# A change to a kernel

A Trainium2 kernel in raw Bass. Each change is traced through the code before it is run; then its result is given, and at the end why.

## The inputs

The reference program's inputs, by name, type and shape:

~~~text
x: float32 [32, 32, 512]
ctx_1024: float32 [32, 257, 512]
mask_1x1xSxS2_bk0: bool [1, 1, 32, 257]
L0_xattn_Wq: float32 [512, 512]
L0_xattn_bq: float32 [512]
L0_xattn_Wk: float32 [512, 512]
L0_xattn_bk: float32 [512]
L0_xattn_Wv: float32 [512, 512]
L0_xattn_bv: float32 [512]
L0_attn_u: float32 [512, 16]
L0_attn_v: float32 [512, 16]
L0_attn_decay_logit: float32 [16]
L0_attn_alpha_logit: float32 [16]
L0_attn_k_base_gate_logit: float32 []
L0_attn_k_base_kernel: float32 [4]
L0_attn_proj_w: float32 [512, 512]
L0_attn_proj_b: float32 [512]
L0_attn_norm1_w: float32 [512]
L0_attn_norm2_w: float32 [512]
L0_attn_mlp_w1: float32 [512, 2048]
L0_attn_mlp_b1: float32 [2048]
L0_attn_mlp_w2: float32 [2048, 512]
L0_attn_mlp_b2: float32 [512]
L0_ffn_Wq: float32 [512, 512]
L0_ffn_Wk: float32 [512, 512]
L0_ffn_Wv: float32 [512, 512]
L0_ffn_Wo: float32 [512, 512]
L0_ffn_g1: float32 [512]
L0_ffn_b1: float32 [512]
L0_ffn_g2: float32 [512]
L0_ffn_b2: float32 [512]
L0_ffn_Wg: float32 [512, 8]
L0_ffn_W1: float32 [8, 512, 256]
L0_ffn_W2: float32 [8, 256, 512]
L1_xattn_wq: float32 [512, 512]
L1_xattn_wk: float32 [512, 512]
L1_xattn_wv: float32 [512, 512]
L1_xattn_wo_w: float32 [512, 512]
L1_xattn_wo_b: float32 [512]
L1_attn_Wq: float32 [512, 512]
L1_attn_bq: float32 [512]
L1_attn_Wk: float32 [512, 512]
L1_attn_bk: float32 [512]
L1_attn_Wv: float32 [512, 512]
L1_attn_bv: float32 [512]
L1_attn_Wo: float32 [512, 512]
L1_attn_bo: float32 [512]
L1_attn_J_attn: float32 [16, 32, 32]
L1_attn_lambda_attn: float32 []
L1_ffn_router_w: float32 [512, 8]
L1_ffn_w1: float32 [8, 512, 512]
L1_ffn_w2: float32 [8, 512, 512]
L1_ffn_shared_gate_up: float32 [512, 1024]
L1_ffn_shared_down: float32 [512, 512]
L1_ffn_shared_gate_w: float32 [512, 1]
~~~

## The kernel

This version passes the check below. Parts that the changes do not touch are left out, as marked.

~~~python
from contextlib import ExitStack
import itertools
import numpy as np
import concourse.bass as bass
from concourse import mybir
ALU = mybir.AluOpType
ACT = mybir.ActivationFunctionType
AX_X = mybir.AxisListType.X
F32 = mybir.dt.float32
F32R = mybir.dt.float32r
U8 = mybir.dt.uint8
U32 = mybir.dt.uint32
I32 = mybir.dt.int32
P = 128
D = 512
C = D // P
BATCH, SEQ = 32, 32
TOK = BATCH * SEQ
T = TOK // P
PB = P // SEQ
# ... lines 21 to 23 left out
KT = 2
HEADS, DK = 16, 32
HG = 4
R = 16
E = 8
# ... lines 29 to 31 left out
NVR = 2
NR = 2
NCL = (C - 1) * BATCH + P
# ... lines 35 to 52 left out
def constants():
    con = np.zeros((P, NCON), np.float32)
    j, i = np.meshgrid(np.arange(P), np.arange(P), indexing="ij")
    same = (j // SEQ) == (i // SEQ)
# ... lines 57 to 60 left out
    q, k = np.meshgrid(np.arange(P) % SEQ, np.arange(P) % SEQ, indexing="ij")
# ... lines 62 to 64 left out
    con[:, -1 - PB:-1] = (np.arange(P)[:, None] // SEQ) == np.arange(PB)
    con[:, -1] = np.arange(P) % SEQ
    return con
DIS = {"earlier": (0, P), "ones": (P, P), "full": (2 * P, T), "tile": (2 * P + T, NT)}
# ... lines 69 to 99 left out
class Jobs:
    def __init__(self):
        self.ready, self.bank, self.drain, self.frees, self.last, self.hi = {}, {}, {}, {}, {}, {}
        self.at, self.count, self.owner = 0, {"act": 0, "dve": 0}, [None] * 8
    def add(self, key, drain, banks=1, unit=None, split=False, at=None):
        self.at = self.at + -self.at % banks if at is None else at
        b = self.at % 8
        before = [self.owner[x] for x in range(b, b + banks) if self.owner[x] is not None]
        need = {}
        for k in before:
            eng, n = self.drain[k]
            need[eng] = max(need.get(eng, 0), n)
        self.frees[key] = need
        for x in range(b, b + banks):
            self.owner[x] = key
        self.at = (b + banks) % 8
        self.bank[key] = b
        self.ready[key] = len(self.ready) + 1
        self.count[drain] += 1
        self.drain[key] = (drain, self.count[drain])
        if split:
            assert drain == "dve"
            self.hi[key] = len(self.hi) + 1
        if unit is not None:
            self.last[unit] = self.ready[key]
def plan():
    J = Jobs()
# ... lines 127 to 178 left out
        for t in range(T):
            J.add((name, t), eng, split=name == "d")
    turn(lambda t: J.add(("pr", t), "dve", unit="1.proj"), "t3")
    for b in range(4):
        for g in range(G):
            for m in range(C):
                J.add(("h1", b, g, m), "dve", unit=f"1.w1.{b}", split=True)
        if b < 3:
            for t in range(T):
                J.add(("o1", b, t), "dve", unit=f"1.w2.{b}")
    turn(lambda t: J.add(("o1", 3, t), "dve", unit="1.w2.3"), "t4", lambda g: features(("q3",), "act", "2.q", g))
    features(("q3",), "act", "2.q", 1)
    for g in range(G):
        for m in range(C):
            J.add(("k3", g, m), "act", unit="2.k")
    dense = itertools.cycle(range(4, 8))
    J.add(("v3", 0), "act", unit="2.v", at=next(dense))
    for t in range(T + 3):
        if t < T:
            J.add(("s3", t), "act", banks=4, at=0)
        if t >= T:
            J.add(("h2", 0, 0, t - T + 1), "dve", unit="2.w1.0", split=True, at=next(dense))
        if 2 <= t < T + 2:
            J.add(("x3", t - 2), "dve", unit="2.o", at=next(dense))
        if 1 <= t < T + 1:
            J.add(("o3", t - 1), "dve", banks=4, split=True, at=0)
        if t + 1 < T:
            J.add(("v3", t + 1), "act", unit="2.v", at=next(dense))
        elif t == T - 1:
            J.add(("h2", 0, 0, 0), "dve", unit="2.w1.0", split=True, at=next(dense))
        if t >= 3:
            J.add(("t6", t - 3), "dve", split=True, at=next(dense))
    def moe(b, t):
        for e in range(2):
            J.add(("o2", b, t, e), "dve", unit=f"2.w2.{b}")
    for b in range(4):
        if b == 0:
            rows("grow")
        for g in range(0 if b else 1, G):
            features(("h2", b), "dve", f"2.w1.{b}", g, True)
        if b == 0:
            J.add(("g3",), "dve")
        if b < 3:
            for t in range(T):
                moe(b, t)
    turn(lambda t: moe(3, t), "t5", lambda g: features(("q4",), "act", "3.q", g))
    features(("q4",), "act", "3.q", 1)
    J.add(("kl",), "act")
    J.add(("vl",), "act")
    J.add(("klt",), "act")
    for b in range(BATCH + 1):
        if b < BATCH:
            J.add(("k4", b), "act", banks=2, unit="3.k", at=0)
            J.add(("v4", b, 0), "dve", unit="3.v", at=2)
        if b >= 1:
            J.add(("p4", b - 1), "act", banks=2, at=4)
# ... lines 235 to 243 stand in the diff
        for m in range(C):
            J.add(("k5", g, m), "act", unit="4.k")
    for g in range(G):
        for m in range(C):
            J.add(("qj", g, m), "act")
    dense = itertools.cycle(range(4, 8))
    J.add(("v5", 0), "dve", unit="4.v", at=next(dense))
    for t in range(T + 3):
        if 2 <= t < T + 2:
            J.add(("x5", t - 2), "dve", unit="4.o", at=next(dense))
        if t < T:
            J.add(("s5", t), "dve", banks=4, at=0)
        if 1 <= t < T + 1:
            J.add(("o5", t - 1), "dve", banks=4, split=True, at=0)
        if t + 1 < T:
            J.add(("v5", t + 1), "dve", unit="4.v", at=next(dense))
        if t >= T - 1:
            J.add(("sg", 0, t - T + 1), "act", unit="5.gate", at=next(dense))
        if 2 <= t < T + 2:
            J.add(("t8", t - 2), "dve", split=True, at=next(dense))
    rows("rrow")
    for m in range(C):
        J.add(("sg", 1, m), "act", unit="5.gate")
        if m == 0:
            J.add(("r6",), "dve")
        if m == 2:
            J.add(("pos",), "dve")
    for g in range(G):
        features(("su",), "dve", "5.up", g, True)
    for t in range(TG):
        J.add(("os", t), "dve", unit="5.down")
    J.add(("xt", 0), "dve", split=True)
    for i in range(NT + 1):
        if i < NT:
            J.add(("m1", i), "act", unit=f"6.w1.{i}")
        if i + 1 < NT:
            J.add(("xt", i + 1), "dve", split=True)
        if i >= 1:
            J.add(("m2", i - 1), "act", unit=f"6.w2.{i - 1}")
        if i < NT:
            J.add(("mt", i), "dve", split=True)
    for t in range(TG, T):
        J.add(("os", t), "dve", unit="5.down.again")
    return J
def build(nc, x, ctx, ctx_t, ctx_last, mask, units, vecs, rows, scalars, small, small2, jbd, con, dis, meta, xs_dram, yt_dram, meta_dram, vd_dram, out):
    J = plan()
    with ExitStack() as stack:
        def sb(name, shape, dt=F32):
            return stack.enter_context(nc.sbuf_tensor(name, shape, dt))
        def sem(name):
            return stack.enter_context(nc.semaphore(name))
        X = sb("X", [P, T, D])
        H = sb("H", [P, T, D])
        h_at = nc.sbuf_base - 4 * T * D
        pool_area = sb("pool_area", [P, 4 * 4096])
        area_at = nc.sbuf_base - 4 * 4 * 4096
# ... lines 300 to 316 left out
        CTh = nc.alloc_sbuf_tensor_at("CTh", [P, NC4, C, KT * P], F32R, offset=h_at)
        CTl = nc.alloc_sbuf_tensor_at("CTl", [P, NC4, C, KT * P], F32R, offset=h_at + 4 * NC4 * C * KT * P)
# ... lines 319 to 323 left out
        XN = sb("XN", [P, 2, D])
# ... lines 325 to 351 left out
        PS = stack.enter_context(nc.psum_tensor("PS", [P, 8, 512], F32))
# ... lines 353 to 386 left out
        ready = sem("ready")
        act_drained = sem("act_drained")
        dve_drained = sem("dve_drained")
# ... lines 390 to 415 left out
        high = sem("high")
# ... lines 417 to 431 left out
        vrow_in = [sem(f"vrow_in{i}") for i in range(NVR)]
# ... lines 433 to 460 left out
        for b in range(BATCH):
            soft["s4", b] = len(soft) + 1
# ... lines 463 to 476 left out
        def banks(key, n=1):
            b = J.bank[key]
            return PS[:, b, :] if n == 1 else PS[:, b:b + n, :]
        QK = A2
        KP = KEYS + 1
        ct_at = lambda base, at: base[:, at:at + C * KP].rearrange("p (c k) -> p c k", c=C)
        ck_at = lambda base, at: base[:, at:at + KT * D].rearrange("p (k d) -> p k d", k=KT)
# ... lines 484 to 489 left out
        CL = [Hf[0:PB, 3 * C * KP:3 * C * KP + D], pool_area[0:PB, free + C * KP + KT * D:free + C * KP + KT * D + D]]
        assert free + C * KP + (KT + 1) * D <= 4 * 4096
        CT += [ct_at(T1f, i * C * KP) for i in range(3)]
        CK += [ck_at(T1f, 3 * C * KP + i * KT * D) for i in range(4)]
        assert 3 * C * KP + 4 * KT * D <= 2 * 4096
# ... lines 495 to 502 left out
        def keys_of(b):
            return banks(("k4", b), 2).rearrange("p a (m k) -> p (a m) k", k=KT * P)
        o = 4096
        take = []
        for shape in ([(C, KEYS)] * 2 + [(KT, D)] * 2 + [(C, KT * P)] * NC4 + [(C, KEYS)] * 2 + [(KT, D)] * 2):
# ... lines 508 to 510 left out
        KTb, Vb, CT4, S4, PT4 = take[0:2], take[2:4], take[4:6], take[6:8], take[8:10]
        sc = SCP[:, :, :].rearrange("p a b -> p (a b)")
        key_bias = sc[:, 0:C * NSPL].rearrange("p (c n) -> p c n", c=C)[:, :, SPL["bk0"][0]]
        ctxl = sc[:, 0:C * BATCH].rearrange("p (c b) -> p c b", c=C)
        KL = sc[:, P:P + C * BATCH].rearrange("p (c b) -> p c b", c=C)
        KLR = S4[0].rearrange("p c k -> p (c k)")[:, 0:D]
        VL = sc[:, 512:1024]
        pl4 = sc[:, 1024:2048].rearrange("p (n d) -> p n d", n=2)
        vrow = XN
# ... lines 520 to 526 left out
        def tok(t):
            return slice(t * P, (t + 1) * P)
        def grp(g):
            return slice(g * 512, (g + 1) * 512)
# ... lines 531 to 551 left out
        def _(sp):
# ... lines 553 to 581 left out
            for j in range(PB):
                sp.dma_start(mk8[j * SEQ:(j + 1) * SEQ, :], mask).then_inc(const_in, 16)
# ... lines 584 to 597 left out
            def load_ck(i):
# ... lines 599 to 604 left out
                sp.dma_start(CK[i % NCK][:, 0:KT, :], ctx[i, 0:KT * P, :].rearrange("(k p) d -> p k d", p=P)).then_inc(ctx_in[i % NCK], 16)
            def load_cl(t):
                if t >= 2:
                    sp.wait_ge(ready, J.ready["u", t - 2])
                sp.dma_start(CL[t % 2], ctx[t * PB:(t + 1) * PB, KT * P, :]).then_inc(cl_in[t % 2], 16)
# ... lines 610 to 614 left out
            for i in range(CT_EARLY, BATCH + CT_EARLY + 3):
                if i < BATCH:
# ... lines 617 to 620 left out
                if 0 <= b < BATCH and b % PB == 0:
                    load_cl(b // PB)
                if 1 <= b < BATCH:
# ... lines 624 to 635 left out
            for b in range(BATCH):
                if b >= NC4:
                    sp.wait_ge(ct_split, b - NC4 + 2)
                sp.dma_start(CT4[b % NC4], ctx_t[b, :, :, 0:KT * P]).then_inc(ctx4_in[b % NC4], 16)
                if b == 1:
# ... lines 641 to 645 left out
                    for hl in range(HG):
                        sp.dma_start(vd_dram[:, hl, :].rearrange("b (h l d) -> b h l d", l=HG, d=DK)[:, :, hl, :],
                                     VL[0:BATCH, :].rearrange("b (h l d) -> b h l d", l=HG, d=DK)[:, :, hl, :]).then_inc(vd_in, 16)
                    sp.wait_ge(vd_in, 16 * HG)
                if b >= 1:
                    v = b - 1
                    if v >= NVR:
                        sp.wait_ge(ready, J.ready["o4", v - NVR])
                    sp.dma_start(vrow[0:HG, v % NVR, :], vd_dram[v]).then_inc(vrow_in[v % NVR], 16)
                if NC4 <= b < NC4 + NT:
                    sp.dma_start(xs_dram[b - NC4], Z).then_inc(zeroed, 16)
            v = BATCH - 1
            sp.wait_ge(ready, J.ready["o4", v - NVR])
            sp.dma_start(vrow[0:HG, v % NVR, :], vd_dram[v]).then_inc(vrow_in[v % NVR], 16)
# ... lines 660 to 685 left out
        def _(pe):
            def wait_banks(key):
                for eng, n in J.frees[key].items():
                    pe.wait_ge(drained[eng], n)
# ... lines 690 to 693 left out
            def split_product(out_, a, b, first, last):
                nc.tensor.matmul(out_, a[0], b[0], start=first, stop=False)
                nc.tensor.matmul(out_, a[0], b[1], start=False, stop=False)
                return nc.tensor.matmul(out_, a[1], b[0], start=False, stop=last)
            def cut(pair, *at):
                return pair[0][at], pair[1][at]
# ... lines 700 to 707 left out
            def feature_major(name, w, src, g, ms=range(C)):
                for m in ms:
                    wait_banks(name + (g, m))
                    for c in range(C):
                        mm = split_product(banks(name + (g, m)), cut(w, slice(None), c, slice(m * P, (m + 1) * P)),
                                           cut(src, slice(None), c, grp(g)), c == 0, c == C - 1)
                    mm.then_inc(ready, 1)
            def token_major(key, w, src, t, chunks=range(C)):
                wait_banks(key)
                for c in chunks:
                    mm = split_product(banks(key), cut(src, slice(None), c, tok(t)), cut(w, slice(None), c, slice(None)),
                                       c == chunks[0], c == chunks[-1])
                mm.then_inc(ready, 1)
            def turn(product, name, first=None, xn=xn):
# ... lines 722 to 725 left out
                for t in range(T - LAG, T):
                    if t == T - TAIL and first is not None:
                        wait((name, TG - 1))
                        first()
                    transpose_tile(name, t, xn, XNB[name])
                wait((name, T - 1))
            def per_token_rows(key, src, name):
                a, n = SPL[name]
                for g in range(G):
                    wait_banks((key, g))
                    for c in range(C):
                        mm = split_product(banks((key, g)), cut((smh, sml_low), slice(None), slice(c * NSPL + a, c * NSPL + a + P)),
                                           cut(src, slice(None), c, grp(g)), c == 0, c == C - 1)
                    mm.then_inc(ready, 1)
            def per_token(key, rows_key, n):
                wait((rows_key, G - 1))
# ... lines 742 to 748 left out
            def wait(key):
                pe.wait_ge(*after(key))
# ... lines 751 to 757 left out
            bk = banks(("wr",), 2)
            for i, b in enumerate((key_bias, v_("bq0"))):
                for c in range(C):
                    mm = nc.tensor.matmul(bk[0:1, i, :], b[:, c:c + 1], W[:, i, c, :], start=(c == 0), stop=(c == C - 1))
            mm.then_inc(ready, 1)
            wq, wk = wait_unit("0.wq"), wait_unit("0.wk")
            for m in range(C):
                wait_banks(("M", m))
                for c in range(C):
                    mm = split_product(banks(("M", m)), cut(wq, slice(None), c, slice(m * P, (m + 1) * P)),
                                       cut(wk, slice(None), c, slice(None)), c == 0, c == C - 1)
                mm.then_inc(ready, 1)
            wait(("wr",))
            wait_banks(("wc",))
            bk = banks(("wc",))
            for n in range(2 * C):
                nc.tensor.transpose(bk[:, n:n + 1], bias_rows[:, n * P:(n + 1) * P], ident[0:1, 0:1])
            nc.tensor.matmul(bk[:, 2 * C:3 * C], ones, both_biases, start=True, stop=True).then_inc(ready, 1)
            for t in range(TG, T):
                transpose_tile("t1", t, xn, XNB["t1"])
            wait(("M", C - 1))
            w = Mh, Ml
            feature_major(("qk",), w, T1, 0)
            wait(("t1", T - 1))
# ... lines 782 to 786 left out
            def values_up(v):
                wait(("u", v))
# ... lines 789 to 792 left out
            for t in range(T + 1):
                if t < T:
                    wait(("qk", t // TG, C - 1))
                    wait_banks(("s", t))
                    for j in range(PB):
                        b = t * PB + j
                        pe.wait_ge(ctx_t_in[b % NCT], 16 * (b // NCT + 1))
                        for c in range(C):
                            mm = nc.tensor.matmul(banks(("s", t))[j * SEQ:(j + 1) * SEQ, 0:KEYS],
                                                  QK[:, c, b * SEQ:(b + 1) * SEQ], CT[b % NCT][:, c, 0:KEYS],
                                                  start=(c == 0), stop=(c == C - 1))
                        mm.then_inc(s_batch if j < PB - 1 else ready, 1)
                if t >= 1:
# ... lines 806 to 808 left out
                    bk = banks(("pt", v))
                    for k in range(KT):
                        nc.tensor.transpose(bk[:, k * P:(k + 1) * P], P1[:, v % 2, k * P:(k + 1) * P], ident)
                    pe.wait_ge(ownlast, v + 1)
                    nc.tensor.transpose(bk[0:PB, KT * P:(KT + 1) * P], PL[:, v % 2, :], ident).then_inc(ready, 1)
                    wait(("pt", v))
                    wait_banks(("u", v))
                    bk = banks(("u", v))
                    for j in range(PB):
                        b = v * PB + j
                        pe.wait_ge(ctx_in[b % NCK], 16 * (b // NCK + 1))
                        for k in range(KT):
                            mm = nc.tensor.matmul(bk[j * SEQ:(j + 1) * SEQ, :], PT1[:, v % 2, k * P + j * SEQ:k * P + (j + 1) * SEQ],
                                                  CK[b % NCK][:, k, :], start=(k == 0), stop=(k == KT - 1), skip_group_check=True)
# ... lines 823 to 825 left out
                    nc.tensor.matmul(bk, PT1[0:PB, v % 2, KT * P:(KT + 1) * P], CL[v % 2], start=False, stop=True,
                                     skip_group_check=True).then_inc(ready, 1)
# ... lines 828 to 840 left out
            def rank_products(t):
                wait(("t2", t))
# ... lines 843 to 851 left out
            for t in range(T):
                wait(("ut", t))
# ... lines 854 to 866 left out
            for t in range(T):
                wait(("kq", t))
# ... lines 869 to 871 left out
            for t in range(T):
                wait(("A", t))
# ... lines 874 to 880 left out
            def project(t):
                wait(("d", t))
                token_major(("pr", t), wp, B1, t)
            turn(project, "t3")
            for b in range(4):
# ... lines 886 to 889 left out
                def mlp_out(t):
                    wait(("h1", b, t // TG, C - 1))
# ... lines 892 to 895 left out
            def self_scores(name, t, pairs, midway=None):
                wait_banks((name, t))
                bk = banks((name, t), 4)
                for hb in range(C):
                    if hb == C // 2 and midway is not None:
                        midway()
                    for hl in range(HG):
                        hs = slice(hl * DK, (hl + 1) * DK)
                        for j in range(PB):
                            js = slice(j * SEQ, (j + 1) * SEQ)
                            ts = slice(t * P + j * SEQ, t * P + (j + 1) * SEQ)
                            for i, (a, k) in enumerate(pairs):
                                a_ = a[hs, hb, ts] if len(a.shape) == 3 else a[hs, hb, t, js]
                                mm = nc.tensor.matmul(bk[js, hl, hb * SEQ:(hb + 1) * SEQ], a_, k[hs, hb, ts],
                                                      start=(i == 0), stop=(i == len(pairs) - 1))
                mm.then_inc(ready, 1)
            def self_values(name, t, V, PTs):
                wait_banks((name, t))
                bk = banks((name, t), 4)
                for hb in range(C):
                    for j in range(PB):
                        js = slice(j * SEQ, (j + 1) * SEQ)
                        for hl in range(HG):
                            h, ps = hb * HG + hl, hl * C + hb
                            mm = nc.tensor.matmul(bk[hl * DK:(hl + 1) * DK, j, hb * SEQ:(hb + 1) * SEQ], V[js, t, h * DK:(h + 1) * DK],
                                                  PTs[js, ps * SEQ:(ps + 1) * SEQ], start=True, stop=True)
# ... lines 922 to 925 left out
            for g in range(G):
                feature_major(("k3",), w, T1, g)
            w = wait_unit("2.v")
            token_major(("v3", 0), w, T1, 0)
            wait(("v3", 0))
            wo3 = wait_unit("2.o")
            for t in range(T + 3):
                if t < T:
                    self_scores("s3", t, [(A0, A1)])
                if t >= T:
                    feature_major(("h2", 0), w1, T1, 0, [t - T + 1])
                if 2 <= t < T + 2:
                    wait(("o3", t - 2))
                    token_major(("x3", t - 2), wo3, T1, t - 2)
                if 1 <= t < T + 1:
                    pe.wait_ge(prob_ready, prob["s3", t - 1])
                    wait(("v3", t - 1))
                    self_values("o3", t - 1, A2t, SCP[:, 2 + (t - 1) % 2, :])
                if t + 1 < T:
                    token_major(("v3", t + 1), w, T1, t + 1)
                if t == T - 1:
                    w1 = wait_unit("2.w1.0")
                    wait(("t6", TG - 1))
                    feature_major(("h2", 0), w1, T1, 0, [0])
                if t >= 3:
                    transpose_tile("t6", t - 3, xn, XNB["t6"])
            wait(("t6", T - 1))
            for b in range(4):
                if b == 0:
                    per_token_rows("grow", T1, "wg")
                w = wait_unit(f"2.w1.{b}")
                for g in range(0 if b else 1, G):
                    feature_major(("h2", b), w, T1, g)
                if b == 0:
                    per_token("g3", "grow", E)
                w2 = wait_unit(f"2.w2.{b}")
                def experts_out(t):
                    wait(("h2", b, t // TG, C - 1))
                    for e in range(2):
                        token_major(("o2", b, t, e), w2, B1, t, chunks=[2 * e, 2 * e + 1])
                if b < 3:
                    for t in range(T):
                        experts_out(t)
            turn(experts_out, "t5", lambda: feature_major(("q4",), wait_unit("3.q"), T1, 0))
            feature_major(("q4",), wait_unit("3.q"), T1, 1)
            wk = wait_unit("3.k")
            pe.wait_ge(ct_split, 1)
            cl = (clh, cll)
            wv = wait_unit("3.v")
            for key, w in ((("kl",), wk), (("vl",), wv)):
                wait_banks(key)
                for c in range(C):
                    mm = split_product(banks(key), cut(cl, slice(None), slice(c * BATCH, c * BATCH + P)),
                                       cut(w, slice(None), c, slice(None)), c == 0, c == C - 1)
                mm.then_inc(ready, 1)
            wait(("kl",))
            wait_banks(("klt",))
# ... lines 983 to 993 stand in the diff
                    pe.wait_ge(ct_split, b + 2)
                    ct = CTh[:, b % NC4, :, :], CTl[:, b % NC4, :, :]
                    wait_banks(("k4", b))
                    bk = keys_of(b)
                    for m in range(C):
                        for c in range(C):
                            mm = split_product(bk[:, m, :], cut(wk, slice(None), c, slice(m * P, (m + 1) * P)),
                                               cut(ct, slice(None), c, slice(None)), c == 0, c == C - 1)
                    mm.then_inc(ready, 1)
                    context_values(b, ct, 0)
                if b >= 1:
                    v = b - 1
                    pe.wait_ge(prob_ready, prob["s4", v])
                    wait_banks(("p4", v))
                    bk = banks(("p4", v), 2)
                    for k in range(KT):
                        for hl in range(HG):
                            mm = nc.tensor.transpose(bk[:, k, hl * P:(hl + 1) * P], S4[v % 2][:, hl, k * P:(k + 1) * P], ident)
                    mm.then_inc(ready, 1)
                    wait_banks(("l4", v))
# ... lines 1014 to 1020 stand in the diff
                    for hb in range(C):
                        for hl in range(HG):
# ... lines 1023 to 1046 stand in the diff
            turn(lambda t: token_major(("x4", t), wo4, T1, t), "t7", lambda: feature_major(("q5",), wait_unit("4.q"), T1, 0))
            feature_major(("q5",), wait_unit("4.q"), T1, 1)
            w = wait_unit("4.k")
            for g in range(G):
                feature_major(("k5",), w, T1, g)
            wait(("k5", G - 1, C - 1))
            for g in range(G):
                for m in range(C):
                    wait_banks(("qj", g, m))
                    nc.tensor.matmul(banks(("qj", g, m)), jb[:, m, :], A2[:, m, grp(g)], start=True, stop=True).then_inc(ready, 1)
            w = wait_unit("4.v")
            token_major(("v5", 0), w, T1, 0)
            wait(("qj", G - 1, C - 1))
            wo5 = wait_unit("4.o")
            def values_part(t, chunks):
                if chunks[0] == 0:
                    wait_banks(("v5", t))
                for c in chunks:
                    mm = split_product(banks(("v5", t)), cut(T1, slice(None), c, tok(t)), cut(w, slice(None), c, slice(None)),
                                       c == 0, c == C - 1)
                if chunks[-1] == C - 1:
                    mm.then_inc(ready, 1)
            def output(t):
                if 0 <= t < T:
                    wait(("o5", t))
                    token_major(("x5", t), wo5, T1, t)
            for t in range(T + 3):
                if t < T:
                    self_scores("s5", t, [(A0, A1), (QJ, A3)], lambda: output(t - 2))
                else:
                    output(t - 2)
                if t + 1 < T:
                    values_part(t + 1, range(0, C // 2))
                if 1 <= t < T + 1:
                    pe.wait_ge(prob_ready, prob["s5", t - 1])
                    wait(("v5", t - 1))
                    self_values("o5", t - 1, A2t, SCP[:, 2 + (t - 1) % 2, :])
                if t + 1 < T:
                    values_part(t + 1, range(C // 2, C))
                if t == T - 1:
                    w1 = wait_unit("5.gate")
                    wait(("t8", TG - 1))
                if t >= T - 1:
                    feature_major(("sg",), w1, T1, 0, [t - T + 1])
                if 2 <= t < T + 2:
                    transpose_tile("t8", t - 2, lambda t: H[:, t, :], XNB["t8"])
            wait(("t8", T - 1))
            per_token_rows("rrow", T1, "router")
            w = wait_unit("5.gate")
            feature_major(("sg",), w, T1, 1, [0])
            per_token("r6", "rrow", E + 1)
            feature_major(("sg",), w, T1, 1, [1, 2])
            pe.wait_ge(sel_ready, 1)
            pe.wait_ge(dis_in, 16)
            wait_banks(("pos",))
            at = banks(("pos",))[:, 0:T * E]
            n_of = banks(("pos",))[:, T * E:T * E + E]
            sel = tiny[:, 5, :]
            nc.tensor.matmul(at, d_("earlier"), sel, start=True, stop=False)
            for t in range(T - 1):
                nc.tensor.matmul(at[:, (t + 1) * E:].rearrange("p (t e) -> p t e", e=E), d_("ones"),
# ... lines 1108 to 1115 left out
            def shared_out(unit, tokens):
                w = wait_unit(unit)
                for t in tokens:
                    wait(("su", t // TG, C - 1))
# ... lines 1120 to 1126 left out
            def tile_product(key, unit, pair, i):
                w = wait_unit(unit)
                wait_banks(key)
                for c in range(C):
                    mm = split_product(banks(key), cut(pair, slice(None), i % 2, slice(c * P, (c + 1) * P)),
                                       cut(w, slice(None), c, slice(None)), c == 0, c == C - 1)
# ... lines 1133 to 1137 left out
            for i in range(NT + 1):
                if i < NT:
                    wait(("xt", i))
# ... lines 1141 to 1143 left out
                if i >= 1:
                    wait(("mt", i - 1))
                    tile_product(("m2", i - 1), f"6.w2.{i - 1}", (HTh, HTl), i - 1)
                if i < NT:
                    wait(("m1", i))
# ... lines 1149 to 1151 left out
        def _(act):
# ... lines 1153 to 1243 left out
            for t in range(T + 1):
# ... lines 1245 to 1248 left out
                if t >= 1:
                    v = t - 1
                    act.wait_ge(ready, J.ready["pt", v])
                    step(nc.scalar.copy(PT1[:, v % 2, 0:KT * P], banks(("pt", v))[:, 0:KT * P]))
                    nc.scalar.copy(PT1[0:PB, v % 2, KT * P:], banks(("pt", v))[0:PB, KT * P:(KT + 1) * P]).then_inc(act_drained, 1)
# ... lines 1254 to 1293 left out
            for t in range(T + 3):
                if t == T - 1:
                    next_after("2.v")
                if t < T:
# ... lines 1298 to 1300 left out
                    bk = banks(("s3", t), 4)
                    nc.scalar.activation(SCP[:, t % 2, :].rearrange("p (l n) -> p l n", l=HG), bk[:, :, 0:P], ACT.Copy,
                                         scale=float(DK) ** -0.5).then_inc(act_drained, 1)
# ... lines 1304 to 1328 left out
            drain_features(("q4",), A0, scale=float(DK) ** -0.5, groups=[0])
# ... lines 1330 to 1332 left out
            drain_features(("q4",), A0, scale=float(DK) ** -0.5, groups=[1])
# ... lines 1334 to 1337 left out
            nc.scalar.copy(KLR[0:BATCH, :], banks(("kl",))[0:BATCH, :]).then_inc(act_drained, 1)
            def high_context(b):
                act.wait_ge(ctx4_in[b % NC4], 16 * (b // NC4 + 1))
                if b >= NC4:
                    act.wait_ge(ready, J.ready["v4", b - NC4, 1])
# ... lines 1343 to 1345 left out
            nc.scalar.copy(VL[0:BATCH, :], banks(("vl",))[0:BATCH, :]).then_inc(act_drained, 1)
            act.wait_ge(ready, J.ready["klt",])
            nc.scalar.copy(KL, banks(("klt",))[:, 0:C * BATCH].rearrange("p (c b) -> p c b", c=C)).then_inc(act_drained, 1)
            act.wait_ge(act_drained, J.drain["klt",][1])
            for b in range(BATCH + 1):
                if b + 1 < BATCH:
                    high_context(b + 1)
                if b < BATCH:
                    act.wait_ge(ready, J.ready["k4", b])
                    step(nc.scalar.copy(KTb[b % 2][:, :, KT * P], KL[:, :, b]))
                    nc.scalar.copy(KTb[b % 2][:, :, 0:KT * P], keys_of(b)).then_inc(act_drained, 1)
                if b == BATCH - 1:
                    next_after("3.k")
                if b == BATCH:
                    next_after("3.v")
                if b >= 1:
                    v = b - 1
                    act.wait_ge(ready, J.ready["p4", v])
                    nc.scalar.copy(PT4[v % 2], banks(("p4", v), 2)).then_inc(act_drained, 1)
                    act.wait_ge(ready, J.ready["l4", v])
                    nc.scalar.copy(pl4[0:HG, v % 2, 0:P], banks(("l4", v))[0:HG, 0:P]).then_inc(act_drained, 1)
                    act.wait_ge(ready, J.ready["o4", v])
                    nc.scalar.copy(T1h[:, :, v * SEQ:(v + 1) * SEQ], banks(("o4", v))[:, 0:P].rearrange("p (h q) -> p h q", h=C)).then_inc(high, 1)
                if b < BATCH:
                    act.wait_ge(bias_ready, soft["s4", b])
                    for hb in range(C):
                        ins = nc.scalar.activation(S4[b % 2][:, hb, :], S4[b % 2][:, hb, :], ACT.Exp, bias=tiny[:, 7 + b % 2, hb:hb + 1],
                                                   accum_out=tiny[:, 9 + b % 2, hb:hb + 1])
                        if hb == C - 1:
# ... lines 1375 to 1512 left out
        def _(dve):
# ... lines 1514 to 1578 left out
            def low(key, pair, at, src=None, bias=None):
                dve.wait_ge(high, J.hi[key])
                hi, lo = pair[0][at], pair[1][at]
# ... lines 1582 to 1588 left out
            A_ = slice(None)
# ... lines 1590 to 1663 left out
            nc.vector.tensor_scalar(tiny[:, 11, 0:1], s_("lam"), float(DK) ** 0.5, None, ALU.mult).then_inc(setup_ready, 1)
# ... lines 1665 to 1667 left out
            for t in range(T):
# ... lines 1669 to 1677 left out
                nc.vector.tensor_scalar(PL[:, t % 2, :], con_("row_of"), P1[:, t % 2, KT * P:KEYS], None, ALU.mult).then_inc(ownlast, 1)
# ... lines 1679 to 1696 left out
            def low_tmp(key, pair, at, i):
                low(key, pair, at, SCP[:, i % NTMP, :])
# ... lines 1699 to 1742 left out
            def softmax_begin(SC):
                s3 = SC.rearrange("p (h k) -> p h k", k=SEQ)
                link(nc.vector.reduce_max(tiny[:, 1, 0:HEADS], s3, AX_X))
                nc.vector.tensor_tensor(s3, s3, bc(tiny[:, 1, 0:HEADS].unsqueeze(2), P, HEADS, SEQ), ALU.subtract).then_inc(bias_ready, 1)
            def softmax_end(name, t, SC, PTs):
                s3 = SC.rearrange("p (h k) -> p h k", k=SEQ)
# ... lines 1749 to 1751 left out
                link(nc.vector.tensor_tensor(s3, s3, bc(tiny[:, 1, 32:48].unsqueeze(2), P, HEADS, SEQ), ALU.mult))
# ... lines 1753 to 1759 left out
            for b in range(BATCH):
                exps["s4", b] = len(exps) + 2
# ... lines 1762 to 1817 left out
                link(nc.vector.tensor_tensor(rank_in[:, 1, :, :], rank_in[:, 1, :, :], bc(con_("before").unsqueeze(1), P, T, E * E), ALU.mult))
# ... lines 1819 to 1823 left out
                    nc.vector.tensor_scalar(sel, sel, 1.5, None, ALU.is_lt).then_inc(sel_ready, 1)
                    dve.wait_ge(sel_ready, 1)
                dve.wait_ge(exp_ready, exps[name])
                if not renorm:
                    link(nc.vector.reduce_sum(tiny[:, 1, 8:16], X6, AX_X))
                link(nc.vector.tensor_tensor(X6, X6, sel, ALU.mult))
                if renorm:
                    link(nc.vector.reduce_sum(tiny[:, 1, 8:16], X6, AX_X))
                link(nc.vector.reciprocal(tiny[:, 1, 16:24], tiny[:, 1, 8:16]))
                link(nc.vector.tensor_tensor(cw[:, :, 0:E], X6, bc(tiny[:, 1, 16:24].unsqueeze(2), P, T, E), ALU.mult))
            def weighted(key, t, e):
                dve.wait_ge(ready, J.ready[key])
                nc.vector.scalar_tensor_tensor(X[:, t, :], banks(key), cw[:, t, e:e + 1], X[:, t, :],
                                               ALU.mult, ALU.add).then_inc(dve_drained, 1)
            def experts_drain(b, t):
                for e in range(2):
                    if e == 1:
                        dve.wait_ge(dve_drained, J.drain["o2", b, t, 0][1])
                    weighted(("o2", b, t, e), t, 2 * b + e)
                return "o2", b, t, 1
            for b in range(4):
                for g in range(0 if b else 1, G):
                    low_relu(b, g)
                next_after(f"2.w1.{b}")
                if b == 0:
                    route("g3", E, True)
                if b == 3:
                    break
                for t in range(T):
                    if b == 0:
                        link(nc.vector.tensor_tensor(X[:, t, :], X[:, t, :], H[:, t, :], ALU.add))
                    else:
                        dve.wait_ge(dve_drained, J.drain["o2", b - 1, t, 1][1])
                    experts_drain(b, t)
                next_after(f"2.w2.{b}")
            turn(lambda t: experts_drain(3, t), "n5", "t5", X, lambda t: low_transposes("t5", t))
            next_after("2.w2.3")
            dve.wait_ge(ct_high, 1)
            nc.vector.tensor_tensor(cll[:, :], sc[:, 0:NCL], clh[:, :].bitcast(F32), ALU.subtract).then_inc(ct_split, 1)
            next_after("3.q")
            def low_context(b):
                dve.wait_ge(ct_high, b + 2)
                nc.vector.tensor_tensor(CTl[:, b % NC4, :, :], CT4[b % NC4], CTh[:, b % NC4, :, :].bitcast(F32),
                                        ALU.subtract).then_inc(ct_split, 1)
            def o4_drain(v):
                dve.wait_ge(high, J.hi["o4", v])
                qs = slice(v * SEQ, (v + 1) * SEQ)
                nc.vector.tensor_tensor(T1l[:, :, qs], banks(("o4", v))[:, 0:P].rearrange("p (h q) -> p h q", h=C),
                                        T1h[:, :, qs].bitcast(F32), ALU.subtract).then_inc(dve_drained, 1)
            low_context(0)
            for b in range(BATCH):
                if b + 1 < BATCH:
                    low_context(b + 1)
                S = S4[b % 2]
                for k in range(KT):
                    dve.wait_ge(ready, J.ready["v4", b, k])
                    nc.vector.tensor_copy(Vb[b % 2][:, k, :], banks(("v4", b, k))).then_inc(dve_drained, 1)
                if b == BATCH - 1:
                    next_after("3.k")
                dve.wait_ge(ready, J.ready["s4", b])
                nc.vector.tensor_tensor(S, banks(("s4", b), 4)[:, :, 0:KEYS], bc(mk[:, :].unsqueeze(1), P, C, KEYS), ALU.mult).then_inc(dve_drained, 1)
                dve.wait_ge(dve_drained, J.drain["s4", b][1])
                link(nc.vector.tensor_tensor(S, S, bc(nm[:, :].unsqueeze(1), P, C, KEYS), ALU.add))
                link(nc.vector.reduce_max(tiny[:, 1, 0:C], S, AX_X))
                nc.vector.tensor_scalar(tiny[:, 7 + b % 2, 0:C], tiny[:, 1, 0:C], -1.0, None, ALU.mult).then_inc(bias_ready, 1)
                if b >= 1:
                    o4_drain(b - 1)
                dve.wait_ge(exp_ready, exps["s4", b])
                link(nc.vector.reciprocal(tiny[:, 1, 8:8 + C], tiny[:, 9 + b % 2, 0:C]))
                nc.vector.tensor_tensor(S, S, bc(tiny[:, 1, 8:8 + C].unsqueeze(2), P, C, KEYS), ALU.mult).then_inc(prob_ready, 1)
            next_after("3.v")
            o4_drain(BATCH - 1)
            def out4_drain(t):
                residual(("x4", t), X, "wo_b")
                return "x4", t
            turn(out4_drain, "n7", "t7", X, lambda t: low_transposes("t7", t))
            next_after("3.o")
            next_after("4.q")
            next_after("4.k")
            bias = row_bias("bv5")
            def drain_values(t):
                dve.wait_ge(ready, J.ready["v5", t])
                nc.vector.tensor_tensor(A2t[:, t, :], banks(("v5", t)), bias, ALU.add).then_inc(dve_drained, 1)
            def scores_drain(t):
                dve.wait_ge(ready, J.ready["s5", t])
                bk = banks(("s5", t), 4)
                nc.vector.scalar_tensor_tensor(SCP[:, t % 2, :].rearrange("p (l n) -> p l n", l=HG), bk[:, :, 0:P], float(DK) ** -0.5,
                                               bc(con_("causal").unsqueeze(1), P, HG, P), ALU.mult, ALU.add).then_inc(dve_drained, 1)
                dve.wait_ge(dve_drained, J.drain["s5", t][1])
                fence()
            drain_values(0)
            for t in range(T + 4):
                if 2 <= t < T + 2:
                    residual(("x5", t - 2), X, "bo5")
                    dve.wait_ge(dve_drained, J.drain["x5", t - 2][1])
                    stats(X, t - 2)
                    base("n8", t - 2)
                if t < T:
                    scores_drain(t)
                    softmax_begin(SCP[:, t % 2, :])
                if 2 <= t < T + 2:
                    norm("n8", "t8", X, t - 2)
                if 1 <= t < T + 1:
                    low_values("o5", t - 1)
                if t == T - 1:
                    next_after("4.v")
                if t + 1 < T:
                    drain_values(t + 1)
                if t < T:
                    softmax_end("s5", t, SCP[:, t % 2, :], SCP[:, 2 + t % 2, :])
                if 2 <= t < T + 2:
                    low_transposes("t8", t - 2)
            next_after("4.o")
            route("r6", E + 1, False)
            te = lambda row: tiny[:, row, :].rearrange("p (t e) -> p t e", e=E)
            sel, place, over, one = te(5), te(2), te(3), te(7)
            tiles, first_tile, end_tile = (tiny[:, 4, i * E:(i + 1) * E] for i in range(3))
            last_slot, both, first_slot = (tiny[:, 8, i * T:(i + 1) * T] for i in range(3))
            part_of, cell = tiny[:, 9, 0:TOP * T], tiny[:, 10, 0:TOP * T]
            slot_w = [tiny[:, 13, k * T:(k + 1) * T] for k in range(TOP)]
            dve.wait_ge(dis_in, 16)
            dve.wait_ge(ready, J.ready["pos",])
            at = banks(("pos",))[:, 0:T * E].rearrange("p (t e) -> p t e", e=E)
            n_of = banks(("pos",))[:, T * E:T * E + E]
            link(nc.vector.tensor_tensor(over, bc(n_of.unsqueeze(2), P, E, T), bc(d_("full").unsqueeze(1), P, E, T), ALU.is_gt))
            link(nc.vector.reduce_sum(tiles, over, AX_X))
            link(nc.vector.tensor_tensor(over, bc(tiles.unsqueeze(1), P, E, E),
                                         con_("before").rearrange("p (e f) -> p e f", f=E), ALU.mult))
            link(nc.vector.reduce_sum(first_tile, over, AX_X))
            nc.vector.scalar_tensor_tensor(place, bc(first_tile.unsqueeze(1), P, T, E), float(P), at,
# ... lines 1954 to 2030 left out
def kernel(**inp):
# ... lines 2032 to 2061 left out
    for h in range(HEADS):
        a = (h % HG) * DK
        jbd[a:a + DK, h // HG, a:a + DK] = A["L1_attn_J_attn"][h]
    ctx = A["ctx_1024"]
    arrays = {
        "x_dram": np.ascontiguousarray(A["x"].reshape(T, P, D)),
        "ctx_dram": np.ascontiguousarray(ctx),
        "ctx_t_dram": np.pad(ctx.transpose(0, 2, 1).reshape(BATCH, C, P, KEYS).transpose(0, 2, 1, 3), ((0, 0), (0, 0), (0, 0), (0, 1))),
        "ctx_last_dram": np.ascontiguousarray(ctx[:, KEYS - 1, :].reshape(BATCH, C, P).transpose(2, 1, 0)),
        "mask_dram": np.ascontiguousarray(A["mask_1x1xSxS2_bk0"].reshape(SEQ, KEYS)),
# ... lines 2072 to 2078 left out
    for name, shape, dt in (("xs_dram", (NT, P, D), F32), ("yt_dram", (TOP * TOK + NT * P, D), F32), ("meta_dram", (P, NT * 2), U32), ("vd_dram", (BATCH, HG, D), F32)):
# ... lines 2080 to 2083 left out
    return r.results[0]["out_dram"].reshape(BATCH, SEQ, D)
~~~

## The check

Each version is built for the chip and then run in the instruction-level simulator with its race detector on. The run must end, and the outputs must be finite and agree with the reference within bounds. A version can fail by a data race, a semaphore race, a deadlock, NaN or inf, wrong values, a read of memory that it has not written, or a refusal by the build. The simulator fills memory that was never written with NaN and refuses most reads of bytes that still belong to an earlier tile.

## Change 1, to the kernel above

~~~diff
--- before.py
+++ after.py
@@ -235,9 +235,10 @@
             J.add(("l4", b - 1), "act", at=6)
         if b < BATCH:
             J.add(("v4", b, 1), "dve", unit="3.v", at=3)
-            J.add(("s4", b), "dve", banks=4, at=4)
         if b >= 1:
             J.add(("o4", b - 1), "dve", split=True, at=2)
+        if b < BATCH:
+            J.add(("s4", b), "dve", banks=4, at=4)
     turn(lambda t: J.add(("x4", t), "dve", unit="3.o"), "t7", lambda g: features(("q5",), "act", "4.q", g))
     features(("q5",), "act", "4.q", 1)
     for g in range(G):
@@ -983,11 +984,34 @@
             for m in range(C):
                 mm = nc.tensor.transpose(banks(("klt",))[:, m * BATCH:(m + 1) * BATCH], KLR[0:BATCH, m * P:(m + 1) * P], ident[0:BATCH, 0:BATCH])
             mm.then_inc(ready, 1)
-            def context_values(b, ct, k):
-                wait_banks(("v4", b, k))
-                for c in range(C):
+            def context_values(b, ct, k, chunks=range(C)):
+                if chunks[0] == 0:
+                    wait_banks(("v4", b, k))
+                for c in chunks:
                     mm = split_product(banks(("v4", b, k)), cut(ct, slice(None), c, slice(k * P, (k + 1) * P)),
                                        cut(wv, slice(None), c, slice(None)), c == 0, c == C - 1)
+                if chunks[-1] == C - 1:
+                    mm.then_inc(ready, 1)
+            def attention_begin(v):
+                wait(("p4", v))
+                wait(("v4", v, 1))
+                wait_banks(("o4", v))
+            def attention_group(v, hb):
+                bk = banks(("o4", v))
+                for k in range(KT):
+                    for hl in range(HG):
+                        out_ = bk[hl * DK:(hl + 1) * DK, hb * SEQ:(hb + 1) * SEQ]
+                        hs = slice((hb * HG + hl) * DK, (hb * HG + hl + 1) * DK)
+                        ps = slice((hl * C + hb) * SEQ, (hl * C + hb + 1) * SEQ)
+                        nc.tensor.matmul(out_, Vb[v % 2][:, k, hs], PT4[v % 2][:, k, ps], start=(k == 0 and hb == 0), stop=False,
+                                         skip_group_check=True)
+            def attention_end(v):
+                wait(("l4", v))
+                pe.wait_ge(vrow_in[v % NVR], 16 * (v // NVR + 1))
+                bk = banks(("o4", v))
+                for hb in range(C):
+                    mm = nc.tensor.matmul(bk[:, hb * SEQ:(hb + 1) * SEQ], vrow[0:HG, v % NVR, hb * P:(hb + 1) * P],
+                                          pl4[0:HG, v % 2, hb * SEQ:(hb + 1) * SEQ], start=False, stop=True, skip_group_check=True)
                 mm.then_inc(ready, 1)
             for b in range(BATCH + 1):
                 if b < BATCH:
@@ -1014,7 +1038,21 @@
                     bk = banks(("l4", v))
                     nc.tensor.transpose(bk[0:HG, 0:P], S4[v % 2][:, :, KT * P], ident).then_inc(ready, 1)
                 if b < BATCH:
-                    context_values(b, ct, 1)
+                    context_values(b, ct, 1, [0, 1])
+                if b >= 1:
+                    attention_begin(v)
+                    attention_group(v, 0)
+                if b < BATCH:
+                    context_values(b, ct, 1, [2])
+                if b >= 1:
+                    attention_group(v, 1)
+                if b < BATCH:
+                    context_values(b, ct, 1, [3])
+                if b >= 1:
+                    attention_group(v, 2)
+                    attention_group(v, 3)
+                    attention_end(v)
+                if b < BATCH:
                     wait(("k4", b))
                     wait_banks(("s4", b))
                     bk = banks(("s4", b), 4)
@@ -1023,24 +1061,6 @@
                             hs = slice(hl * DK, (hl + 1) * DK)
                             mm = nc.tensor.matmul(bk[hb * SEQ:(hb + 1) * SEQ, hl, 0:KEYS], A0[hs, hb, b * SEQ:(b + 1) * SEQ],
                                                   KTb[b % 2][hs, hb, :], start=True, stop=True)
-                    mm.then_inc(ready, 1)
-                if b >= 1:
-                    wait(("l4", v))
-                    wait(("v4", v, 1))
-                    pe.wait_ge(vrow_in[v % NVR], 16 * (v // NVR + 1))
-                    wait_banks(("o4", v))
-                    bk = banks(("o4", v))
-                    for hb in range(C):
-                        for k in range(KT):
-                            for hl in range(HG):
-                                out_ = bk[hl * DK:(hl + 1) * DK, hb * SEQ:(hb + 1) * SEQ]
-                                hs = slice((hb * HG + hl) * DK, (hb * HG + hl + 1) * DK)
-                                ps = slice((hl * C + hb) * SEQ, (hl * C + hb + 1) * SEQ)
-                                nc.tensor.matmul(out_, Vb[v % 2][:, k, hs], PT4[v % 2][:, k, ps], start=(k == 0 and hb == 0), stop=False,
-                                                 skip_group_check=True)
-                    for hb in range(C):
-                        mm = nc.tensor.matmul(bk[:, hb * SEQ:(hb + 1) * SEQ], vrow[0:HG, v % NVR, hb * P:(hb + 1) * P],
-                                              pl4[0:HG, v % 2, hb * SEQ:(hb + 1) * SEQ], start=False, stop=True, skip_group_check=True)
                     mm.then_inc(ready, 1)
             wo4 = wait_unit("3.o")
             wait(("o4", BATCH - 1))
~~~

### Trace

1. Hunks in order.
- Hunk 1, `plan()`: the job `("s4", b)` (banks 4-7, drained by dve) moves behind `("o4", b - 1)` (bank 2, dve, split). This alters `ready`, `drain` and possibly `frees` numbers.
- Hunk 2, PE: `context_values` takes `chunks`. The new `attention_begin`, `attention_group` and `attention_end` write `banks(("o4", v))` from Vb, PT4, vrow and pl4.
- Hunk 3, PE: the second half of `v4` (bank 3) is cut into chunks [0,1], [2], [3], with attention groups between them. The `s4` products come after all of that.
- Hunk 4, PE: the old attention block behind `s4` is removed, with its waits on l4, v4, vrow_in and the banks of o4. No DVE, ACT or SP line changes.

2. Bank owners under the new plan. Take trip b=1. k4(1) takes banks 0-1, v4(1,0) bank 2, p4(0) banks 4-5, l4(0) bank 6, v4(1,1) bank 3, o4(0) bank 2, s4(1) banks 4-7. Bank 2 before o4(0) belongs to v4(1,0), so `frees` names its dve count. Banks 4-7 before s4(1) belong to p4(0), l4(0) and s4(0). These owners are the same as before the swap, because o4 and s4 share no bank. Trip 32 has only p4, l4 and o4 of 31, with no s4. The owners hold.

3. Does the order of `ready` increments on PE match `add`? In trip 1 PE ends v4(1,1) in `context_values(b, ct, 1, [3])`, where `chunks[-1] == C - 1` gives the increment. `attention_end(0)` follows with its own, then s4(1) with the remaining `mm.then_inc(ready, 1)`. The plan adds v4(1,1), o4(0), s4(1). In trip 0 there is v4(0,1), then s4(0). In trip 32 only o4(31) closes. The orders agree, and the Trainium skill's TensorE page says matmuls complete in program order, so the ready counts are sound.

4. Were waits lost with the removed block? Old: `wait(("l4", v))`, `wait(("v4", v, 1))`, the vrow wait, `wait_banks(("o4", v))`. New: `attention_begin` holds p4, v4 and the banks; `attention_end` holds l4 and vrow_in. The groups read only Vb and PT4, covered by v4 and p4; pl4 and vrow are read only in `attention_end`. The p4 wait is newly explicit and necessary, since l4 alone used to follow it on ACT. Nothing is missing here.

5. Do the interleaved groups disturb PSUM accumulation? v4(1,1) accumulates in bank 3 and o4(0) in bank 2. The PSUM page of the Trainium skill clears written bits per bank and quadrant, so a start in one bank leaves the other alone. Inside bank 2, `start=(k == 0 and hb == 0)` fires once per hl, each in its own 32-partition quadrant, and later hb columns find clear bits and overwrite. The vrow products then add with `start=False`. Shapes and operands are those of the removed lines. Sound.

6. Are drains counted in the order in which DVE performs them? `add` does `self.count[drain] += 1` and stores it in `self.drain[key]`, so the number is the position in plan order. DVE must increment `dve_drained` in that same order. Let N be the count before v4(0,0).
- New plan: v4(0,0)=N+1, v4(0,1)=N+2, s4(0)=N+3.
- b=1: v4(1,0)=N+4, v4(1,1)=N+5, o4(0)=N+6, s4(1)=N+7.

7. The DVE loop, printed whole and untouched by the diff, does the two `Vb` copies, then the `S` multiply with `.then_inc(dve_drained, 1)`, then `dve.wait_ge(dve_drained, J.drain["s4", b][1])`, and only later `if b >= 1: o4_drain(b - 1)`.
- b=0: the increments reach N+3, and the wait is for N+3. It passes.
- b=1: the copies bring N+5, the s4(1) multiply brings N+6, and the wait is for N+7.
The missing increment is o4(0)'s, made by `o4_drain(0)`, which stands behind the wait on the same DVE queue. p4, l4 and k4 are planned as "act", and ACT lines there increment `act_drained` or `high`. No printed line of another engine raises `dve_drained`.

8. Can DVE get that far? PE in trip 1 needs prob_ready for s4(0), p4(0) and l4(0) drained by ACT, v4(0,1) at N+2, bank 2 at N+4, and vrow for 0, which SP loads in its b=1 trip without an o4 wait. s4(1) needs k4(1) drained and banks 4-7 free: s4(0) at N+3 plus ACT's p4 and l4. All are met, so s4(1) becomes ready, DVE multiplies, and then stands still for ever at N+6.

9. What happens around the stall? PE goes on to trip 2. `ct_split` 4 comes from `low_context(2)` at the start of DVE's trip 1. `wait_banks(("v4", 2, 0))` asks for o4(0), count N+6, which s4(1)'s multiply has supplied. PE then overwrites bank 2 before o4(0) is drained by DVE, and nothing printed orders that write behind ACT's copy of o4(0) into T1h either. That is a second fault from the same miscount: an unordered PSUM access, though ACT may well have finished by then. PE next stops at `prob_ready` for s4(1), which DVE never raises. ACT waits for p4(1), and SP in turn on later `ct_split` or `o4` values.

10. Remaining places. Middle trips never run. The chunk lists [0,1], [2], [3] cover C=4 with one start and one stop. The Vb and PT4 double slots keep their order, since o4(v) precedes v4(v+2,·) on PE.

11. Weighing. The plan was renumbered and PE reordered, but DVE keeps s4 before o4. The self-wait in DVE's trip 1 needs N+7 with only N+6 obtainable, on every schedule. The early reuse of bank 2 is an unordered pair that a race detector might name before the stop, as it comes from PE's trip 2. The certain failure is the hang, so the forecast is a deadlock at b=1, with the bank 2 race as the alternative.

Verdict before the run: it deadlocks (chance of passing: 2 in 100).

### Result

The version failed with a data race.

~~~text
PsumBankConflict: PSUM bank conflict (core 0): PE WRITE(PS) and the earlier Activation READ(PS) both use PSUM bank 2, partitions 0-31, and nothing orders them: the earlier instruction is Activation instruction #449 and engine PE is only synchronized with Activation instructions through #448.
Prior Instruction I-15180 : ACT TensorCopy wait:S[ready]>=377 out=[dt.float32r@T1h_set:[[4096, 128], [1024, 4], [1, 32]]] in=[dt.float32@PS_set+1024:[[4096, 128], [1, 128]]]  update:S[high]++1
Current Instruction I-6301 :  PE Matmult wait:S[dve_drained]>=277 out=[dt.float32@PS_set+1024:[[4096, 128], [1, 512]]] in=[dt.float32r@Wh_set:[[4096, 128], [1, 512]], dt.float32r@CTh_60_set:[[2048, 128], [1, 128]]] start_tensor_calc=True stop_tensor_calc=False tile_size=(128, 128) tile_position=(0, 0) 
~~~

## Trying a fix

Step 9 found this: PE's Matmult, passing at S[dve_drained]>=277, overwrites bank 2 unordered behind ACT's TensorCopy #449 (S[ready]>=377); PE knows only #448. Step 7 gives the miscount. DVE must drain o4(b - 1) before s4(b); restoring the plan would misnumber `ready` against PE.

~~~diff
--- before.py
+++ after.py
@@ -1901,4 +1901,6 @@
                 if b == BATCH - 1:
                     next_after("3.k")
+                if b >= 1:
+                    o4_drain(b - 1)
                 dve.wait_ge(ready, J.ready["s4", b])
                 nc.vector.tensor_tensor(S, banks(("s4", b), 4)[:, :, 0:KEYS], bc(mk[:, :].unsqueeze(1), P, C, KEYS), ALU.mult).then_inc(dve_drained, 1)
@@ -1907,6 +1909,4 @@
                 link(nc.vector.reduce_max(tiny[:, 1, 0:C], S, AX_X))
                 nc.vector.tensor_scalar(tiny[:, 7 + b % 2, 0:C], tiny[:, 1, 0:C], -1.0, None, ALU.mult).then_inc(bias_ready, 1)
-                if b >= 1:
-                    o4_drain(b - 1)
                 dve.wait_ge(exp_ready, exps["s4", b])
                 link(nc.vector.reciprocal(tiny[:, 1, 8:8 + C], tiny[:, 9 + b % 2, 0:C]))
~~~

DVE now counts v4(b,0), v4(b,1), o4(b - 1), s4(b), as planned, so the self-wait is reachable and the bank 2 reuse follows `o4_drain`, which follows ACT's copy through `high`. The new risk is a cycle at the earlier `high` wait. PE and ACT reach o4(b - 1) needing only the two `Vb` copies and earlier work from DVE, so none appears. Left-out helper lines could still hide a second fault. Chance of passing: 91 in 100.

The patched version passed the check.

The pass confirms the drain order and shows no second fault behind it; the patched version was not run on a chip. The patch cures the fault and keeps the whole change. `o4_drain(b - 1)` leaves the stretch in which ACT could run the exponentials, so that overlap is given up. The forecast's "the two `Vb` copies" names one too many: `wait_banks(("o4", v))` needs only the `v4(b,0)` copy. The final `o4_drain(BATCH - 1)` already follows the plan.

## Why change 1 failed

The rule comes from the code: `self.count[drain] += 1` makes each drain number a place in plan order, so a wait for that number means its job only if DVE increments in the same order. Before the change, plan and DVE both put `s4` first. On a chip DVE's own wait for N+7 would hang (not run), and the PSUM page says that a read which collides with a write mostly gets wrong data.

The trace in hindsight. Step 11 went wrong. Steps 6 to 9 found the miscount and the very pair reported. Step 11 then placed the hang first because it held "on every schedule".

The race was just as certain. The message objects because "nothing orders them", not because of timing, so step 9's "ACT may well have finished by then" did not weaken it. PE makes the write in its trip 2 while it can still move, and the conflict is raised there, before a standstill can be found. Following PE's waits in trip 2 (`ct_split` 4, then banks 0-1, freed by ACT's copy of `k4(1)`, then N+6) was enough to rank it.

Step 10's "Middle trips never run" also contradicts step 9: PE enters trip 2. Step 9's "ACT waits for p4(1)" is false as well: ACT would stop earlier, still in its trip 1, at `act.wait_ge(bias_ready, soft["s4", b])`, because DVE raises `bias_ready` for `s4(1)` only after its wait for N+7.

That hang is absent from the patched version, where `o4_drain(0)` comes before the wait.

To carry over. When jobs are reordered in a plan that numbers drains by position, check that the draining engine increments in the new order. If a wait is met by the wrong increment, look for the unordered bank reuse it lets through before forecasting the hang.
